# A change to a kernel

A Trainium2 kernel in raw Bass. Each change is traced through the code before it is run; then its result is given, and at the end why.

## The inputs

From the reference program:

~~~python
kernel_name = 'mk_seq_postln_d1_jaxref_r8_254fb9'
_drawn_inputs = setup_inputs
def setup_inputs(seed: int=0):
    np.random.seed(seed)
    _w = jnp.asarray
    def _L0_attn_setup():
        import jax, jax.numpy as jnp
        import numpy as np
        NUM_HEADS = 16
        HIDDEN = 128
        HEAD = HIDDEN // NUM_HEADS
        key = jax.random.key(seed)
        k1, k2 = jax.random.split(key)
        embeddings = jax.random.normal(k1, (4, 256, HIDDEN), dtype=jnp.float32)
        w_qkv = jax.random.normal(k2, (HIDDEN, 3 * HIDDEN), dtype=jnp.float32) * (1.0 / np.sqrt(HIDDEN))
        return {'embeddings': embeddings, 'w_qkv': w_qkv}
    _L0_attn_in = _L0_attn_setup()
    def _L0_ffn_setup():
        import jax, jax.numpy as jnp
        import numpy as np
        B, S, D = (2, 64, 128)
        E, K, I = (16, 8, 128)
        I_SH = 128
        ROUTE_SCALE = 2.826
        key = jax.random.key(seed)
        ks = jax.random.split(key, 8)
        s = 0.02
        return {'x': jax.random.normal(ks[0], (B, S, D), dtype=jnp.float32), 'gate_w': jax.random.normal(ks[1], (E, D), dtype=jnp.float32) * s, 'expert_bias': jnp.zeros((E,), dtype=jnp.float32), 'w_gate': jax.random.normal(ks[2], (E, I, D), dtype=jnp.float32) * s, 'w_up': jax.random.normal(ks[3], (E, I, D), dtype=jnp.float32) * s, 'w_down': jax.random.normal(ks[4], (E, D, I), dtype=jnp.float32) * s, 'shared_gate_w': jax.random.normal(ks[5], (I_SH, D), dtype=jnp.float32) * s, 'shared_up_w': jax.random.normal(ks[6], (I_SH, D), dtype=jnp.float32) * s, 'shared_down_w': jax.random.normal(ks[7], (D, I_SH), dtype=jnp.float32) * s}
    _L0_ffn_in = _L0_ffn_setup()
    _d = {'L0_attn_embeddings': _L0_attn_in['embeddings'], 'L0_attn_w_qkv': _L0_attn_in['w_qkv'], 'L0_ffn_gate_w': _L0_ffn_in['gate_w'], 'L0_ffn_expert_bias': _L0_ffn_in['expert_bias'], 'L0_ffn_w_gate': _L0_ffn_in['w_gate'], 'L0_ffn_w_up': _L0_ffn_in['w_up'], 'L0_ffn_w_down': _L0_ffn_in['w_down'], 'L0_ffn_shared_gate_w': _L0_ffn_in['shared_gate_w'], 'L0_ffn_shared_up_w': _L0_ffn_in['shared_up_w'], 'L0_ffn_shared_down_w': _L0_ffn_in['shared_down_w']}
    _x0 = _d['L0_attn_embeddings']
    _d['L0_attn_embeddings'] = jax.random.normal(jax.random.fold_in(jax.random.key(seed), 1), (8, 512, 128), dtype=_x0.dtype)
    del _x0
    return _d
def setup_inputs(seed=0):
    import zlib
    import numpy as np
    out = dict(_drawn_inputs(seed))
    spreads = {'L0_ffn_expert_bias': (0.0, 0.8)}
    factors = {'L0_ffn_gate_w': 8.0,
     'L0_ffn_w_gate': 8.0,
     'L0_ffn_w_up': 8.0,
     'L0_ffn_w_down': 8.0,
     'L0_ffn_shared_gate_w': 8.0,
     'L0_ffn_shared_up_w': 8.0,
     'L0_ffn_shared_down_w': 8.0}
    for name, (base, spread) in spreads.items():
        noise = np.random.default_rng([zlib.crc32(name.encode()), seed]).standard_normal(out[name].shape)
        drawn = base * np.exp(spread * noise) if base else spread * noise
        out[name] = jnp.asarray(drawn.astype(out[name].dtype))
    for name, factor in factors.items():
        out[name] = (out[name] * factor).astype(out[name].dtype)
    return out
~~~

## The kernel

This version passes the check below. Parts that the changes do not touch are left out, as marked.

~~~python
import math
from contextlib import ExitStack
import concourse.bass as bass
from concourse import mybir
F32 = mybir.dt.float32
F32R = mybir.dt.float32r
ALU = mybir.AluOpType
ACT = mybir.ActivationFunctionType
AX_X = mybir.AxisListType.X
P = 128
BATCHES, SEQ, HIDDEN = 8, 512, 128
HEADS, HEAD = 16, 8
TILES = SEQ // P
GROUP = 4
GROUPS = HEADS // GROUP
# ... lines 16 to 19 left out
AHEAD = 2
UNIT = TILES * GROUP
SCORES = GROUPS * UNIT
# ... lines 23 to 59 left out
def used_in(use, first, last, ahead=False):
# ... lines 61 to 72 left out
def bank_user_before(use, first, last, ahead=False):
# ... lines 74 to 87 left out
EXPERTS, TOP_K = 16, 8
NETS = EXPERTS + 1
# ... lines 90 to 94 left out
DMA = 16
ATT_SCALE = 1.0 / math.sqrt(HIDDEN)
# ... lines 97 to 104 left out
def slot_loads(g, units):
    return DMA * 2 * (units - (g == 0))
def build(nc, x, xT, w_qkv, w_unit, w_nets, w_downs, gate_wT, expert_bias, out):
# ... lines 108 to 111 left out
    out_tiles = out.rearrange("b (t p) d -> p (b t) d", p=P)
    with ExitStack() as whole:
        def keep(name, shape, dt=F32):
            return whole.enter_context(nc.sbuf_tensor(name, shape, dt))
        stream = keep("stream", [P, BATCHES * TILES, HIDDEN])
        nets_high = keep("nets_high", [P, NETS, 2, P], F32R)
        nets_low = keep("nets_low", [P, NETS, 2, P], F32R)
        nets_down = keep("nets_down", [P, NETS, P])
        downs_high = keep("downs_high", [P, SPLITS, P], F32R)
        downs_low = keep("downs_low", [P, SPLITS, P], F32R)
        ident = keep("ident", [P, P])
# ... lines 123 to 150 left out
class RouteState:
    def __init__(self, nc, ctx, combine_rows):
        def sb(name, shape, dt=F32):
            return ctx.enter_context(nc.sbuf_tensor(name, shape, dt))
        def sem(name):
            return ctx.enter_context(nc.semaphore(name))
# ... lines 157 to 161 left out
        self.stats = sb("stats", [P, 2, TILES, 6])
        self.moments = sb("moments", [P, 2, TILES, 2])
        self.shifted = sb("shifted", [P, 2, TILES])
        self.scale = sb("scale", [P, 2, TILES])
        self.table = sb("table", [P, 1])
        self.minus_half = sb("minus_half", [P, TILES])
        self.epsilon = sb("epsilon", [P, TILES])
# ... lines 169 to 189 left out
        self.moments_ready = [sem("moments_in"), sem("moments_out")]
        self.shifted_ready = [sem("shifted_in"), sem("shifted_out")]
        self.scale_ready = [sem("scale_in"), sem("scale_out")]
        self.x1_ready = sem("x1_ready")
        self.x1_kept = sem("x1_kept")
# ... lines 195 to 208 left out
class ContextState:
    def __init__(self, nc, ctx):
# ... lines 211 to 216 left out
        self.ps_turned = ctx.enter_context(nc.psum_tensor("ps_turned", [P, SEQ], F32))
        self.ps_sum = ctx.enter_context(nc.psum_tensor("ps_sum", [P, SEQ], F32))
        self.context_step = ctx.enter_context(nc.semaphore("context_step"))
        self.exp_done = ctx.enter_context(nc.semaphore("exp_done"))
# ... lines 221 to 229 left out
        self.ps_gate = [c.ps_bank[LAST_BANK["first gate", 0]], c.ps_k[1]]
        self.ps_up = [c.ps_bank[LAST_BANK["first up", 0]], c.ps_k[2], c.ps_bank[2]]
        self.ps_y = c.ps_k[0]
# ... lines 233 to 236 left out
    last = pe.matmul(dst[:], nets_high[:, s, j, :], r.x1T_high[:], start=False, stop=False)
    if with_low:
        last = pe.matmul(dst[:], nets_high[:, s, j, :], r.x1T_low[:], start=False, stop=True)
# ... lines 240 to 243 left out
        last = pe.matmul(dst[:, t * P:(t + 1) * P], c.context_T[:, odd, t * P:(t + 1) * P], ident[:],
                         start=True, stop=True)
    last.then_inc(c.turned, 1)
def stage_context(act, c, pair, src, wait_ready):
# ... lines 248 to 251 left out
    act.copy(c.context_raw[:], turned[:, :, :, 0:HEAD + 1]).then_inc(c.staged, 1)
# ... lines 253 to 257 left out
def add_context(pool, c, stream, pair, b, second, wait_added=True):
# ... lines 259 to 261 left out
    for j in range(PAIR):
        pool.tensor_tensor(c.context[:, :, j],
# ... lines 264 to 266 left out
                           ALU.mult).then_inc(c.ready, 1)
    pool.wait_ge(c.ready, PAIR * (pair + 1))
    n = PAIR * GROUP * HEAD
    cols = stream[:, bass.ds(b * TILES, TILES), second * n:(second + 1) * n]
    pool.tensor_tensor(cols, cols, c.context[:].rearrange("p t j h e -> p t (j h e)"),
                       ALU.add).then_inc(c.added, 1)
def take_moments(dve, r, tile, i):
    for t in range(TILES):
        dve.bn_stats(r.stats[:, i, t, :], tile(t))
    dve.drain()
    for t in range(TILES):
        last = dve.bn_aggr(r.moments[:, i, t, :], r.stats[:, i, t, :])
    last.then_inc(r.moments_ready[i], 1)
def take_scale(pool, r, b, i):
    pool.wait_ge(r.moments_ready[i], b + 1)
    pool.tensor_tensor(r.shifted[:, i, :], r.moments[:, i, :, 1], r.epsilon[:], ALU.add
                       ).then_inc(r.shifted_ready[i], 1)
    pool.wait_ge(r.shifted_ready[i], b + 1)
    pool.tensor_tensor(r.scale[:, i, :], r.shifted[:, i, :], r.minus_half[:], ALU.pow
                       ).then_inc(r.scale_ready[i], 1)
def normalise(dve, r, dst, tile, b, i, done):
    dve.wait_ge(r.scale_ready[i], b + 1)
    for t in range(TILES):
        last = dve.tensor_scalar(dst[:, t, :], tile(t), r.moments[:, i, t, 0:1], r.scale[:, i, t:t + 1],
                                 ALU.subtract, ALU.mult)
# ... lines 292 to 294 left out
def normalise_stream(dve, r, stream, b, first):
    if not first:
        dve.wait_ge(r.x1_turned, b)
        dve.wait_ge(r.x1_kept, b)
    normalise(dve, r, r.x1, stream_tile(stream, b), b, 0, r.x1_ready)
def keep_x1(pool, r, stream, b):
    pool.wait_ge(r.x1_ready, b + 1)
    pool.tensor_tensor(stream[:, bass.ds(b * TILES, TILES), :], r.x1[:],
                       r.ones[:].rearrange("p (t d) -> p t d", t=TILES), ALU.mult).then_inc(r.x1_kept, 1)
# ... lines 304 to 306 left out
        last = pe.transpose(dst[:, t * P:(t + 1) * P], r.x1[:, t, :], ident[:])
    last.then_inc(r.x1_turned, 1)
def copy_x1T(act, r, src, b, first):
# ... lines 310 to 313 left out
    act.copy(r.x1T[:], src[:]).then_inc(r.x1T_ready, 1)
def round_x1T(act, r):
    act.copy(r.x1T_high[:], r.x1T[:]).then_inc(r.x1T_highs, 1)
def split_x1T(dve, r, b):
    dve.wait_ge(r.x1T_highs, b + 1)
    dve.tensor_tensor(r.x1T_low[:], r.x1T[:], r.x1T_high[:].bitcast(F32), ALU.subtract
                      ).then_inc(r.x1T_split, 1)
def gate(pe, r, dst, b):
    pe.wait_ge(r.x1T_ready, b + 1)
    for t in range(TILES):
        last = pe.matmul(dst[:, t * EXPERTS:(t + 1) * EXPERTS], r.x1T[:, t * P:(t + 1) * P],
                         r.gate_w[:], start=True, stop=True)
    last.then_inc(r.gates_ready, 1)
def decay_gates(act, r, src, b):
    act.wait_ge(r.gates_ready, b + 1)
    act.activation(r.decay[:].rearrange("p t e -> p (t e)"), src[:, 0:TILES * EXPERTS], ACT.Exp,
                   scale=-1.0).then_inc(r.decayed, 1)
def select_experts(dve, r, b, part):
    if part == 0:
        dve.wait_ge(r.decayed, b + 1)
        dve.tensor_scalar(r.decay1[:], r.decay[:], 1.0, None, ALU.add)
        dve.drain()
        dve.reciprocal(r.score[:], r.decay1[:])
        dve.drain()
        dve.tensor_tensor(r.select[:], r.score[:],
                          r.bias[:].unsqueeze(1).to_broadcast([P, TILES, EXPERTS]), ALU.add)
        dve.drain()
    if part == 1:
        for t in range(TILES):
            dve.max(r.top[:, t, :], r.select[:, t, :])
        dve.drain()
        for t in range(TILES):
            dve.match_replace(r.struck[:, t, :], r.top[:, t, :], r.select[:, t, :], STRUCK)
        dve.drain()
    if part == 2:
        dve.tensor_tensor(r.chosen[:], r.struck[:], r.select[:], ALU.not_equal)
        dve.drain()
        dve.tensor_tensor(r.picked[:], r.chosen[:], r.score[:], ALU.mult)
        dve.drain()
        dve.tensor_reduce(r.total[:], r.picked[:], AX_X, ALU.add)
        dve.drain()
        dve.reciprocal(r.inverse[:], r.total[:])
        dve.drain()
        dve.scalar_tensor_tensor(out=r.combine[:], in0=r.picked[:], scalar=ROUTE_SCALE,
                                 in1=r.inverse[:].unsqueeze(2).to_broadcast([P, TILES, EXPERTS]),
                                 op0=ALU.mult, op1=ALU.mult).then_inc(r.combine_ready, 1)
def turn_combine(pe, r, ident, dst, b):
    pe.wait_ge(r.combine_ready, b + 1)
    for t in range(TILES):
        last = pe.transpose(dst[0:EXPERTS, t * P:(t + 1) * P], r.combine[:, t, :], ident[:])
    last.then_inc(r.combine_turned, 1)
def copy_combine(act, r, src, b, first):
# ... lines 366 to 369 left out
    act.copy(r.combine_T[:], src[0:EXPERTS, :]).then_inc(r.combine_copied, 1)
# ... lines 371 to 374 left out
def load_weights(sp, r, i):
    sp.dma_start(r.weights[:, 4 * i:4 * i + 4, :],
                 r.combine_rows[4 * i:4 * i + 4, :].unsqueeze(0).to_broadcast([P, 4, SEQ])
                 ).then_inc(r.weights_loaded[i], DMA)
def attention(nc, whole, r, c, f, stream, nets_high, nets_low, nets_down, downs_high, downs_low, ident, x_tiles, xT,
              w_qkv, w_unit, w_nets, w_downs, gate_wT, expert_bias, q_rows, k_rows):
    with ExitStack() as ctx:
        def sb(name, shape, dt=F32):
            return ctx.enter_context(nc.sbuf_tensor(name, shape, dt))
        def sem(name):
            return whole.enter_context(nc.semaphore(name))
        q_aug = sb("q_aug", [P, GROUPS, SEQ], F32R)
        k_aug = sb("k_aug", [P, GROUPS, SEQ], F32R)
        v_ones = sb("v_ones", [P, GROUPS, TILES, GROUP, 32])
        probs = sb("probs", [P, TILES, GROUP, SEQ])
        xT_sb = sb("xT_sb", [P, SEQ])
        w_sb = sb("w_sb", [P, 3 * HIDDEN])
        w_unit_sb = sb("w_unit_sb", [P, 2, P])
        unit_high = sb("unit_high", [P, 2, SEQ], F32R)
        unit_part = sb("unit_part", [P, 2, SEQ])
# ... lines 395 to 397 left out
        qk_raw = sb("qk_raw", [P, 2, SEQ])
        qk_high = sb("qk_high", [P, 2, SEQ], F32R)
        qk_low = sb("qk_low", [P, 2, SEQ], F32R)
# ... lines 401 to 405 left out
        ps_bank = c.ps_bank + [c.ps_turned]
# ... lines 407 to 428 left out
        stream_loaded = [sem(f"stream_loaded{part}") for part in range(GROUPS)]
# ... lines 430 to 442 left out
        slot_loaded = [sem(f"slot_loaded{g}") for g in range(GROUPS)]
# ... lines 444 to 456 left out
        def sync(sp):
            def load_xT(column):
                sp.dma_start(xT_sb[:], xT[:, bass.ds(column, SEQ)]).then_inc(xT_loaded, DMA)
            def load_slot(g):
                sp.dma_start(k_aug[:, g, :].bitcast(F32),
                             k_rows[g * GROUP:(g + 1) * GROUP].rearrange("h r s -> (h r) s")
                             ).then_inc(slot_loaded[g], DMA)
                sp.dma_start(q_aug[:, g, :].bitcast(F32),
                             q_rows[g * GROUP:(g + 1) * GROUP].rearrange("h r s -> (h r) s")
                             ).then_inc(slot_loaded[g], DMA)
# ... lines 467 to 486 left out
            def load_stream(part):
                n = BATCHES * TILES // GROUPS
                sp.dma_start(stream[:, part * n:(part + 1) * n, :], x_tiles[:, part * n:(part + 1) * n, :]
                             ).then_inc(stream_loaded[part], DMA)
            def load_consts():
                sp.dma_start(r.gate_w[:], gate_wT).then_inc(r.consts_loaded, DMA)
                sp.dma_start(r.bias[:], expert_bias.unsqueeze(0).to_broadcast([P, EXPERTS])
                             ).then_inc(r.consts_loaded, DMA)
                sp.dma_start(nets_down[:].rearrange("p n d -> p (n d)"), w_downs).then_inc(r.downs_loaded, DMA)
            def body(b, first=False, last=False):
                for g in range(GROUPS):
                    u = GROUPS * b + g
                    if g == 0 and not last:
                        column = (b + 1) * SEQ
# ... lines 501 to 504 left out
                    if not last or g == 0:
                        if not (first and g == 0):
                            sp.wait_ge(scores_k, UNIT * u)
                        if g > 0:
                            sp.wait_ge(rows_written, 6 * DMA * (b + 2))
                        load_slot((g + 3) % GROUPS)
                    if not last or g < GROUPS - 1:
                        spread_shift(u + 1, (g + 1) % GROUPS)
# ... lines 513 to 516 left out
                    if g == 0 and not last:
                        sp.wait_ge(slot_loaded[3], slot_loads(3, b + 1))
# ... lines 519 to 532 left out
            with sp.Fori(1, BATCHES - 1) as b:
                body(b)
            body(BATCHES - 1, last=True)
# ... lines 536 to 538 left out
        def gpsimd(pool):
            def place_v(u, g):
                at = V_COLUMN[g % PAIR]
                pool.tensor_tensor(v_ones[:, g, :, :, at:at + HEAD],
# ... lines 543 to 545 left out
                                   ALU.mult).then_inc(v_placed, 1)
            def split_shift(u):
                pool.wait_ge(shift_staged, u + 1)
                pool.wait_ge(shift_loaded, 2 * DMA * u)
                pool.tensor_tensor(shift[:, 0, :], shift_raw[:], r.ones[0:GROUP * TILES, 0:P], ALU.mult
                                   ).then_inc(shift_high, 1)
                pool.wait_ge(shift_high, u + 1)
                pool.tensor_tensor(shift[:, 1, :], shift_raw[:], shift[:, 0, :].bitcast(F32), ALU.subtract
                                   ).then_inc(shift_split, 1)
            def split_qk(b, i):
                pool.wait_ge(qk_staged, 2 * (b - 1) + i + 1)
                pool.wait_ge(rows_written, 6 * DMA * b)
                pool.tensor_tensor(qk_high[:, i, :], qk_raw[:, i, :], r.ones[:], ALU.mult
                                   ).then_inc(qk_highs, 1)
                pool.wait_ge(qk_highs, 2 * b + i + 1)
                pool.tensor_tensor(qk_low[:, i, :], qk_raw[:, i, :], qk_high[:, i, :].bitcast(F32), ALU.subtract
# ... lines 562 to 564 left out
            def split_net(e):
# ... lines 566 to 568 left out
                pool.tensor_tensor(high, net_raw[:], r.ones[:, 0:2 * P], ALU.mult).then_inc(net_high, 1)
                pool.wait_ge(net_high, e + 1)
                pool.tensor_tensor(low, net_raw[:], high.bitcast(F32), ALU.subtract).then_inc(net_split, 1)
                pool.wait_ge(net_split, e + 1)
            def split_downs():
                odd = nets_down[:, 1:, :].rearrange("p (j two) d -> p j two d", two=2)[:, :, 0, :]
                ones = r.ones[:, 0:P].unsqueeze(1).to_broadcast([P, SPLITS, P])
                pool.wait_ge(r.downs_loaded, DMA)
                pool.tensor_tensor(downs_high[:], odd, ones, ALU.mult).then_inc(r.downs_high_made, 1)
                pool.wait_ge(r.downs_high_made, 1)
                pool.tensor_tensor(downs_low[:], odd, downs_high[:].bitcast(F32), ALU.subtract
                                   ).then_inc(r.downs_split, 1)
            def body(b, first=False, last=False):
                for g in range(GROUPS):
                    u = GROUPS * b + g
                    if not (last and g == GROUPS - 1):
                        split_shift(u + 1)
                    if not (first and g == 0) and not (last and g > 0):
                        pool.wait_ge(context_step, 4 * u)
                        pool.wait_ge(v_staged, b + 1 if g == 0 else b + 2)
                        place_v(u + 3, (g + 3) % GROUPS)
# ... lines 590 to 592 left out
                    if last and g == 2:
                        take_scale(pool, r, 0, 0)
                        keep_x1(pool, r, stream, 0)
                    if g == 2 and not first:
                        for loaded in stream_loaded[1:]:
                            pool.wait_ge(loaded, DMA)
                        add_context(pool, c, stream, 2 * b - 1, b - 1, 1)
                    if g == 3:
                        if first:
                            pool.wait_ge(stream_loaded[0], DMA)
                        add_context(pool, c, stream, 2 * b, b, 0, not first)
# ... lines 604 to 611 left out
                    elif last and g < 2:
                        split_net(NETS - 2 + g)
                        if g == 0:
                            load_net(NETS - 1)
            pool.memset(ident[:], 0.0).then_inc(ident_zeroed, 1)
            pool.wait_ge(ident_zeroed, 1)
            pool.affine_select(out=ident[:], in_=ident[:], compare_op=ALU.not_equal, fill=1.0,
# ... lines 619 to 621 left out
            for g in range(GROUPS):
# ... lines 623 to 625 left out
            pool.memset(r.minus_half[:], -0.5).then_inc(r.consts_set, 1)
            pool.memset(r.epsilon[:], EPS).then_inc(r.consts_set, 1)
            pool.wait_ge(v_pads_set, 1 + GROUPS)
            pool.wait_ge(r.consts_set, 3)
            pool.wait_ge(v_staged, 1)
            for g in range(GROUPS):
# ... lines 632 to 634 left out
            with pool.Fori(1, BATCHES - 1) as b:
                body(b)
            body(BATCHES - 1, last=True)
        def scalar(act):
            def copy_context(pair, odd, first):
# ... lines 640 to 642 left out
                act.copy(c.context_T[:, odd, :], ps_ctx[:]).then_inc(c.copied, 1)
            def stage_shift(u, src):
                act.wait_ge(maxima_turned, u + 1)
                act.wait_ge(shift_split, u)
                act.copy(shift_raw[:], src[0:GROUP * TILES, 0:P]).then_inc(shift_staged, 1)
            def first_shift(src):
                act.wait_ge(maxima_turned, 1)
                act.copy(shift_raw[:], src[0:GROUP * TILES, 0:P]).then_inc(shift_staged, 1)
                act.copy(shift[:, 0, :], src[0:GROUP * TILES, 0:P]).then_inc(shift_high, 1)
            def stage_qk(b, i, src):
                act.wait_ge(qk_projected, 2 * b + i + 1)
                act.wait_ge(qk_split, 2 * (b - 1) + i + 1)
                act.copy(qk_raw[:, i, :], src[:]).then_inc(qk_staged, 1)
            def first_unit_high(i, src):
                act.wait_ge(unit_projected, i + 1)
                act.copy(unit_high[:, i, :], src[:]).then_inc(unit_highs, 1)
            def first_qk(i, src):
                act.wait_ge(qk_projected, i + 1)
                act.copy(qk_high[:, i, :], src[:]).then_inc(qk_highs, 1)
            def stage_v(b, src, first):
                act.wait_ge(v_projected, b + 1)
                if not first:
                    act.wait_ge(v_placed, GROUPS * b)
                act.copy(v_stage[:].rearrange("p t d -> p (t d)"), src[:]).then_inc(v_staged, 1)
            def body(b, first=False, last=False):
                for g in range(GROUPS):
                    u = GROUPS * b + g
                    for t in range(TILES):
                        for h in range(GROUP):
                            i = UNIT * g + 4 * t + h
                            if h == 0 and not (first and g == 0):
                                act.wait_ge(context_step, TILES * (u - 1) + t + 1)
                            act.wait_ge(scores_k, SCORES * b + i + 1)
                            act.activation(probs[:, t, h, :], score_slot(i, last)[:], ACT.Exp,
                                           scale=ATT_SCALE).then_inc(exp_done, 1)
# ... lines 678 to 709 left out
            with act.Fori(1, BATCHES - 1) as b:
                body(b)
            body(BATCHES - 1, last=True)
        def vector(dve):
            def take_maximum(u, b, i, parity, wait_turned):
                if wait_turned:
                    dve.wait_ge(maxima_turned, u - 1)
                dve.wait_ge(scores_q, SCORES * b + i + 1)
                h, t = q_head_tile(i)
                dve.tensor_reduce(maxima[:, parity, TILES * h + t:TILES * h + t + 1],
                                  bank("q", (i - UNIT * AHEAD) % SCORES)[:],
                                  AX_X, ALU.max).then_inc(scores_q_used, 1)
            def first_shift_low():
                dve.wait_ge(shift_high, 1)
                dve.tensor_tensor(shift[:, 1, :], shift_raw[:],
                                  shift[:, 0, :].bitcast(F32), ALU.subtract).then_inc(shift_split, 1)
            def first_qk_low(i, src):
                dve.wait_ge(qk_highs, i + 1)
                dve.tensor_tensor(qk_low[:, i, :], src[:], qk_high[:, i, :].bitcast(F32),
                                  ALU.subtract).then_inc(qk_split, 1)
            def take_row_kinds():
                dve.wait_ge(ident_set, 1)
                dve.tensor_reduce(row_kind[:], ident[:].rearrange("p (h r d) -> p r h d", h=GROUP, r=ROWS // HEAD),
                                  mybir.AxisListType.XY, ALU.add).then_inc(row_kinds, 1)
                dve.wait_ge(row_kinds, 1)
                dve.tensor_scalar(high_sign[:], row_kind[:], -2.0, 1.0, ALU.mult, ALU.add).then_inc(row_signs, 1)
                dve.memset(pad_value[:, 0:1], 0.0).then_inc(row_signs, 1)
                dve.tensor_scalar(pad_value[:, 1:2], row_kind[:, 3:4], -1.0, None, ALU.mult).then_inc(row_signs, 1)
                dve.wait_ge(row_signs, 3)
            def first_unit_rows(i, src, rows):
                low = 1 + i
                dve.wait_ge(unit_highs, i + 1)
                dve.tensor_scalar(unit_part[:, i, :], unit_high[:, i, :].bitcast(F32), high_sign[:, low:low + 1],
                                  pad_value[:, i:i + 1], ALU.mult, ALU.add).then_inc(unit_parts, 1)
                dve.wait_ge(unit_parts, i + 1)
                dve.scalar_tensor_tensor(rows[:, 0, :], src[:], row_kind[:, low:low + 1], unit_part[:, i, :],
                                         ALU.mult, ALU.add).then_inc(unit_rows, 1)
            def body(b, first=False, last=False):
                for g in range(GROUPS):
                    u = GROUPS * b + g
                    maxima_of_next = not last or g < AHEAD
                    for i in range(UNIT):
                        if maxima_of_next:
                            take_maximum(u + AHEAD, b, UNIT * (g + AHEAD) + i, g % 2, i == 0)
                        at = UNIT * g + i
                        if at == 32 and last:
                            take_moments(dve, r, stream_tile(stream, 0), 0)
                            normalise_stream(dve, r, stream, 0, True)
# ... lines 758 to 772 left out
            for u in range(AHEAD):
                for i in range(UNIT):
                    take_maximum(u, 0, UNIT * u + i, u, False)
# ... lines 776 to 780 left out
            with dve.Fori(1, BATCHES - 1) as b:
                body(b)
            body(BATCHES - 1, last=True)
        def tensor(pe):
            def score_q(i):
                g = i // UNIT
                h, t = q_head_tile(i)
                rows = slice(h * ROWS, (h + 1) * ROWS)
                return pe.matmul(bank("q", (i - UNIT * AHEAD) % SCORES)[:], q_aug[rows, g, t * P:(t + 1) * P],
                                 k_aug[rows, g, :], start=True, stop=True).then_inc(scores_q, 1)
            def score_k(i, last):
                g, t, h = i // UNIT, i // 4 % 4, i % 4
                rows = slice(h * ROWS, (h + 1) * ROWS)
                return pe.matmul(score_slot(i, last)[:], k_aug[rows, g, t * P:(t + 1) * P], q_aug[rows, g, :],
                                 start=True, stop=True).then_inc(scores_k, 1)
            def weigh_values(u, g, t, pairs_before):
                pe.wait_ge(exp_done, UNIT * u + GROUP * (t + 1))
# ... lines 798 to 807 left out
            def wait_bank(use, b, first=False, last=False, ahead=False):
                user = bank_user_before(use, first, last, ahead)
                if user is None:
                    return
                (what, n), ago = user
                b = b - ago
                if what == "q":
                    pe.wait_ge(scores_q_used, SCORES * b + n + UNIT * AHEAD + 1)
                if what == "max":
                    pe.wait_ge(shift_staged, GROUPS * b + n + 2)
                if what == "context":
                    pe.wait_ge(c.staged, 2 * b + n)
                if what == "qk":
                    pe.wait_ge(qk_staged, 2 * b + n + 1)
                if what == "v":
                    pe.wait_ge(v_staged, b + 2)
            def turn_maxima(u, parity, dst):
                pe.wait_ge(scores_q_used, UNIT * (u + 1))
                pe.transpose(dst[0:GROUP * TILES, 0:P], maxima[:, parity, :], ident[:]
                             ).then_inc(maxima_turned, 1)
            def project_qk(i, dst):
                return pe.matmul(dst[:], w_sb[:, i * HIDDEN:(i + 1) * HIDDEN], xT_sb[:], start=True, stop=True)
            def keep_busy(dst):
                project_qk(0, dst)
            def project_v(dst):
                for t in range(TILES):
                    last = pe.matmul(dst[:, t * P:(t + 1) * P], xT_sb[:, t * P:(t + 1) * P],
                                     w_sb[:, 2 * HIDDEN:3 * HIDDEN], start=True, stop=True)
                last.then_inc(v_projected, 1)
            def body(b, first=False, last=False):
                for g in range(GROUPS):
                    u = GROUPS * b + g
# ... lines 840 to 850 stand in the diff
                            pe.wait_ge(scores_q_used, UNITS * UNIT)
                        else:
                            before = slot_user_before(i, last)
# ... lines 854 to 859 stand in the diff
                            if last:
                                keep_busy(bank("qk", part))
                            else:
                                pe.wait_ge(xT_loaded, DMA * (b + 2))
                                project_qk(part, bank("qk", part)).then_inc(qk_projected, 1)
                        if i == V_AFTER:
                            wait_bank(("v", 0), b, first, last)
                            if last:
                                keep_busy(bank("v", 0))
                            else:
                                project_v(bank("v", 0))
                        if i == X1_AFTER and last:
                            pe.wait_ge(shift_staged, UNITS)
                            turn_x1(pe, r, ident, small_bank(last, "x1", 0), 0)
                        if i == CONTEXT_AFTER[0] and not first:
                            wait_bank(("context", 0), b, first, last)
                            turn_context(pe, c, ident, 2 * b - 1, 1, small_bank(last, "context", 0))
                        if i == CONTEXT_AFTER[1]:
# ... lines 878 to 881 left out
                            turn_context(pe, c, ident, 2 * b, 0, small_bank(last, "context", 1))
# ... lines 883 to 886 left out
                        if i == FIRST_GATE_AFTER and last:
                            pe.wait_ge(r.decayed, 1)
                            pe.wait_ge(r.x1T_split, 1)
                            net_products(pe, nets_high, nets_low, r, 0, 0, f.ps_gate[0]).then_inc(f.gate_ready, 1)
                        if i == LAST_COMBINE_AFTER and last:
                            pe.wait_ge(c.staged, 2 * b + 1)
                            turn_combine(pe, r, ident, small_bank(last, "combine", 0), 0)
                        if i + SCORES == WEIGH_AFTER[-1] and not first:
                            weigh_values(GROUPS * b - 1, GROUPS - 1, TILES - 1, None)
                        if last and i == SCORES - 2:
                            continue
                        if last and i == SCORES - 1:
                            weigh_values(UNITS - 1, GROUPS - 1, TILES - 2, 2 * b + 1)
                            pe.wait_ge(r.combine_copied, 1)
                            net_products(pe, nets_high, nets_low, r, 0, 1, f.ps_up[0]).then_inc(f.up_ready, 1)
                        if i in WEIGH_AFTER:
                            of, t = divmod(WEIGH_AFTER.index(i), TILES)
                            weigh_values(GROUPS * b + of, of, t, None if first and of < PAIR else 2 * b + of // PAIR)
# ... lines 905 to 920 left out
            for u in range(AHEAD):
                if u == 0:
                    pe.wait_ge(unit_rows, 2)
                else:
                    pe.wait_ge(slot_loaded[u], slot_loads(u, 1))
                for i in range(UNIT * u, UNIT * (u + 1)):
                    wait_bank(("q", i + UNIT * AHEAD), -1, ahead=True)
                    score_q(i)
                    if i == UNIT + 2:
# ... lines 930 to 932 left out
            with pe.Fori(1, BATCHES - 1) as b:
                body(b)
            body(BATCHES - 1, last=True)
            weigh_values(UNITS - 1, GROUPS - 1, TILES - 1, None)
        return Programs(sync, gpsimd, scalar, vector, tensor)
def feed_forward(nc, whole, r, c, f, stream, nets_high, nets_low, nets_down, downs_high, downs_low, ident,
                 out_tiles):
    STEPS = NETS + 1
    LAG = 4
    RING = 6
    LAST = NETS - 1
    def before(s, ring):
        n = s - ring
# ... lines 946 to 951 stand in the diff
    with ExitStack() as ctx:
        def sb(name, shape, dt=F32):
            return ctx.enter_context(nc.sbuf_tensor(name, shape, dt))
        def sem(name):
            return whole.enter_context(nc.semaphore(name))
        silu = sb("silu", [P, UP_RING, SEQ])
        gated = sb("gated", [P, UP_RING, SEQ])
        hidden = sb("hidden", [P, RING, SEQ])
        yT = sb("yT", [P, SEQ])
        y_sum = sb("y_sum", [P, TILES, HIDDEN])
        result = sb("result", [P, TILES, HIDDEN])
        hidden_high = sb("hidden_high", [P, SPLIT_RING, SEQ], F32R)
        hidden_low = sb("hidden_low", [P, SPLIT_RING, SEQ], F32R)
# ... lines 965 to 970 stand in the diff
        hidden_done = sem("hidden_done")
        hidden_highs = sem("hidden_highs")
        hidden_split = sem("hidden_split")
        down_done = sem("down_done")
        y_copied = sem("y_copied")
        y_turned = sem("y_turned")
        y_summed = sem("y_summed")
        result_ready = sem("result_ready")
        stored = sem("stored")
        LN_IN, TURN_X1, COPY_X1T, GATE, ROUTE, TURN_COMBINE, COPY_COMBINE = 1, 5, 5, 6, 7, 14, 14
        COPY_Y, TURN_Y, SUM_Y, LN_OUT = 3, 5, 6, 13
        def sync(sp):
            def store(b):
                tile = b * TILES if isinstance(b, int) else sp.snap(b * TILES)
                sp.wait_ge(result_ready, b + 1)
                sp.dma_start(out_tiles[:, bass.ds(tile, TILES), :], result[:]).then_inc(stored, DMA)
            def body(b, first=False, last=False):
                if not first:
                    store(b - 1)
                if not last:
                    write_combine(sp, r, b + 1)
                    for i in range(4):
                        sp.wait_ge(hidden_done, EXPERTS * b + 4 * (i + 1))
                        load_weights(sp, r, i)
            body(0, first=True)
# ... lines 996 to 1003 stand in the diff
                    if 1 <= s <= LAST:
                        e = s - 1
                        if e % 4 == 0:
                            pool.wait_ge(r.weights_loaded[e // 4], DMA * (b + 1))
                        pool.wait_ge(gated_done, NETS * b + s + 1)
                        db, n = before(s, RING)
                        if not (first and db < 0):
                            pool.wait_ge(down_done, NETS * (b + db) + n + 1)
                        pool.tensor_tensor(hidden[:, s % RING, :], gated[:, s % UP_RING, :], r.weights[:, e, :],
                                           ALU.mult).then_inc(hidden_done, 1)
                    if s == LN_IN and not last:
                        take_scale(pool, r, b + 1, 0)
                    if s == LN_IN + 2 and not last:
                        keep_x1(pool, r, stream, b + 1)
                    if s == SUM_Y + 1 and not first:
                        take_scale(pool, r, b - 1, 1)
                    if s == 3 and first:
                        add_context(pool, c, stream, 2 * BATCHES - 1, BATCHES - 1, 1)
            body(0, first=True)
# ... lines 1023 to 1030 stand in the diff
            def round_hidden(b, n, first):
                j = n // 2
                act.wait_ge(hidden_done, EXPERTS * b + n)
                if j >= SPLIT_RING:
                    act.wait_ge(down_done, NETS * b + n - 2 * SPLIT_RING + 1)
                elif not first:
                    act.wait_ge(down_done, NETS * (b - 1) + n + 2 * (SPLITS - SPLIT_RING) + 1)
                act.copy(hidden_high[:, j % SPLIT_RING, :], hidden[:, n % RING, :]).then_inc(hidden_highs, 1)
            def body(b, first=False, last=False):
                for s in range(STEPS):
                    if s <= LAST:
                        if s == 0 and first:
                            act.activation(r.table[:], r.minus_half[:, 0:1], ACT.Silu)
                        act.wait_ge(gate_ready, NETS * b + s + 1)
                        db, n = before(s, UP_RING)
                        if not (first and db < 0):
                            act.wait_ge(gated_done, NETS * (b + db) + n + 1)
                        if s == 0 and first:
                            act.wait_ge(c.context_step, TILES * UNITS)
                        act.activation(silu[:, s % UP_RING, :], ps_gate[s % 2][:], ACT.Silu).then_inc(silu_done, 1)
                        if s == 0 and first:
                            act.copy(c.context_T[:, 1, :], c.ps_sum[:]).then_inc(c.copied, 1)
                    if s == 2 and first:
                        stage_context(act, c, 2 * BATCHES - 1, c.ps_turned, True)
                    if s == STEPS - 1 and not last:
                        act.wait_ge(up_ready, NETS * (b + 1))
                        if not first:
                            act.wait_ge(stored, DMA * b)
                        round_x1T(act, r)
                    if splits(s):
                        round_hidden(b, s - 2, first)
                    if s == COPY_Y and not first:
                        copy_y(b - 1)
                    if s == COPY_X1T and not last:
                        copy_x1T(act, r, ps_route, b + 1, False)
                    if s == COPY_COMBINE and not last:
                        copy_combine(act, r, ps_route, b + 1, False)
                    if s == GATE + 1 and not last:
                        decay_gates(act, r, ps_route, b + 1)
            body(0, first=True)
# ... lines 1071 to 1077 stand in the diff
                dve.wait_ge(r.x1_kept, b + 1)
                dve.tensor_tensor(y_sum[:], ps_out[:].rearrange("p (t d) -> p t d", t=TILES),
                                  stream[:, bass.ds(b * TILES, TILES), :], ALU.add).then_inc(y_summed, 1)
                dve.drain()
                take_moments(dve, r, lambda t: y_sum[:, t, :], 1)
            def finish(b):
                normalise(dve, r, result, lambda t: y_sum[:, t, :], b, 1, result_ready)
            def split_hidden(b, n):
                j = n // 2
                dve.wait_ge(hidden_highs, SPLITS * b + j + 1)
                dve.tensor_tensor(hidden_low[:, j % SPLIT_RING, :], hidden[:, n % RING, :],
                                  hidden_high[:, j % SPLIT_RING, :].bitcast(F32), ALU.subtract
                                  ).then_inc(hidden_split, 1)
            def gate_up(b, s, first):
                dve.wait_ge(silu_done, NETS * b + s + 1)
                dve.wait_ge(up_ready, NETS * b + s + 1)
                if s == 0:
                    db, n = before(0, RING)
                    if not first:
                        dve.wait_ge(down_done, NETS * (b + db) + n + 1)
                    dst = hidden[:, 0, :]
                else:
                    db, n = before(s, UP_RING)
                    if n > 0 and not (first and db < 0):
                        dve.wait_ge(hidden_done, EXPERTS * (b + db) + n)
                    dst = gated[:, s % UP_RING, :]
                dve.tensor_tensor(dst, silu[:, s % UP_RING, :], ps_up[s % UP_RING][:], ALU.mult).then_inc(gated_done, 1)
            def body(b, first=False, last=False):
                for s in range(STEPS):
                    if s <= LAST:
                        gate_up(b, s, first)
                    if s == 2 and first:
                        invert_context(dve, c, 2 * BATCHES - 1, True)
                    if s == STEPS - 1 and not last:
# ... lines 1112 to 1114 left out
                    if s == LN_IN - 1 and not last:
                        take_moments(dve, r, stream_tile(stream, b + 1), 0)
                    if s == LN_IN + 1 and not last:
                        normalise_stream(dve, r, stream, b + 1, False)
                    if s in (ROUTE, ROUTE + 2, ROUTE + 4) and not last:
                        select_experts(dve, r, b + 1, (s - ROUTE) // 2)
                    if s == SUM_Y and not first:
                        sum_y(b - 1)
                    if s == LN_OUT and not first:
                        finish(b - 1)
            body(0, first=True)
# ... lines 1126 to 1134 stand in the diff
                    return
                if s == 0:
                    pe.wait_ge(r.x1T_highs, b + 1)
                if s in (1, 2) and first:
                    pe.wait_ge(c.exp_done, SCORES * BATCHES - (2 if s == 2 else 3))
                db, n = before(s, 2)
                if not (first and db < 0):
                    pe.wait_ge(silu_done, NETS * (b + db) + n + 1)
                def low_weights(j, dst):
                    pe.matmul(dst[:], nets_low[:, s, j, :], r.x1T_high[:], start=True, stop=False)
                def high_weights(j, dst, x, stop):
                    return pe.matmul(dst[:], nets_high[:, s, j, :], x[:], start=False, stop=stop)
                ps_g, ps_u = ps_gate[s % 2], ps_up[s % UP_RING]
# ... lines 1148 to 1152 left out
                if not (first and db < 0):
                    pe.wait_ge(gated_done, NETS * (b + db) + n + 1)
# ... lines 1155 to 1160 left out
            def down(b, n, first):
                if n == 0:
                    pe.wait_ge(gated_done, NETS * b + 1)
                    if not first:
                        pe.wait_ge(y_copied, b)
                elif n % 2 == 1:
# ... lines 1167 to 1169 left out
                    pe.matmul(ps_y[:], downs_low[:, j, :], high, start=False, stop=False)
                    pe.matmul(ps_y[:], downs_high[:, j, :], high, start=False, stop=False)
                    pe.wait_ge(hidden_split, SPLITS * b + j + 1)
                    pe.matmul(ps_y[:], downs_high[:, j, :], low, start=False, stop=False).then_inc(down_done, 1)
                    return
                else:
                    pe.wait_ge(hidden_done, EXPERTS * b + n)
                pe.matmul(ps_y[:], nets_down[:, n, :], hidden[:, n % RING, :],
                          start=n == 0, stop=n == LAST).then_inc(down_done, 1)
            def turn_y(b):
                pe.wait_ge(y_copied, b + 1)
                for t in range(TILES):
                    last = pe.transpose(ps_out[:, t * P:(t + 1) * P], yT[:, t * P:(t + 1) * P], ident[:])
                last.then_inc(y_turned, 1)
            def body(b, first=False, last=False):
                for s in range(STEPS):
                    if s <= LAST:
                        gate_up(b, s, first)
                    if s == 2 and first:
                        pe.wait_ge(c.exp_done, SCORES * BATCHES)
                        turn_context(pe, c, ident, 2 * BATCHES - 1, 1, c.ps_turned)
                    if s >= LAG:
                        down(b, s - LAG, first)
                    elif s < LAG - 1 and not first:
                        down(b - 1, s + STEPS - LAG, False)
                    if s == TURN_X1 and not last:
                        pe.wait_ge(r.combine_copied, b + 1)
                        turn_x1(pe, r, ident, ps_route, b + 1)
                    if s == TURN_Y and not first:
                        turn_y(b - 1)
                    if s == GATE and not last:
                        gate(pe, r, ps_route, b + 1)
                    if s == TURN_COMBINE and not last:
                        turn_combine(pe, r, ident, ps_route, b + 1)
            pe.wait_ge(r.downs_loaded, DMA)
            pe.wait_ge(r.downs_split, 1)
            body(0, first=True)
            with pe.Fori(1, BATCHES - 1) as b:
                body(b)
# ... lines 1209 to 1215 stand in the diff
    import concourse.bacc as bacc
    from concourse.bass_utils import run_bass_kernel_spmd
    def array(name):
        return np.asarray(inputs[name])
    def first_unit(w):
        rows = np.zeros((P, 2, GROUP, ROWS // HEAD, HEAD), w.dtype)
        rows[:, :, :, :SHIFT_ROW // HEAD] = w.reshape(P, 3, HEADS, 1, HEAD)[:, :2, :GROUP]
        return rows
    x = array("L0_attn_embeddings")
    gates = np.concatenate([array("L0_ffn_shared_gate_w")[None], array("L0_ffn_w_gate")]).transpose(2, 0, 1)
# ... lines 1226 to 1245 left out
~~~

## The check

Each version is built for the chip and then run in the instruction-level simulator with its race detector on. The run must end, and the outputs must be finite and agree with the reference within bounds. A version can fail by a data race, a semaphore race, a deadlock, NaN or inf, wrong values, a read of memory that it has not written, or a refusal by the build. The simulator fills memory that was never written with NaN and refuses most reads of bytes that still belong to an earlier tile. The race detector takes semaphore waits and drains, with what follows from them, as order. Queue order serves between TensorE's matmuls and transposes, except in the row-tile case below; on another engine it does not order a compute instruction's write after an earlier compute instruction's read, whatever the distance. It also counts as data races, when nothing orders them, two engines on one PSUM bank and 32-partition quadrant, reads included; two matmuls from different row tiles of one tiling mode into one bank and quadrant; and two Pool instructions in which different Q7 cores both read or both write the same 16 partitions, the cores being counted from each operand's start partition. A wait on an engine's compute instruction covers its earlier compute instructions. Most reads of SBUF or PSUM bytes last written under another tensor's name are refused, padding included.

## Change 1, to the kernel above

~~~diff
--- before.py
+++ after.py
@@ -840,11 +840,6 @@
                     maxima_of_next = not last or g < AHEAD
                     g_next = (g + AHEAD) % GROUPS
                     for i in range(UNIT * g, UNIT * (g + 1)):
-                        if maxima_of_next:
-                            if i == UNIT * g:
-                                pe.wait_ge(slot_loaded[g_next], slot_loads(g_next, b + 1 + (g + AHEAD) // GROUPS))
-                            wait_bank(("q", i), b, first, last)
-                            score_q((i + UNIT * AHEAD) % SCORES)
                         if i == UNIT * g:
                             pe.wait_ge(shift_loaded, 2 * DMA * (u + 1))
                         if last and i - TAIL - len(ps_k) in (0, 1):
@@ -854,6 +849,11 @@
                             if not first or before >= 0:
                                 pe.wait_ge(exp_done, SCORES * b + before + 1)
                         score_k(i, last)
+                        if maxima_of_next:
+                            if i == UNIT * g:
+                                pe.wait_ge(slot_loaded[g_next], slot_loads(g_next, b + 1 + (g + AHEAD) // GROUPS))
+                            wait_bank(("q", i), b, first, last)
+                            score_q((i + UNIT * AHEAD) % SCORES)
                         if i in QK_AFTER:
                             part = QK_AFTER.index(i)
                             wait_bank(("qk", part), b, first, last)
@@ -946,6 +946,10 @@
         while n < 0 and n + STEPS > LAST:
             n -= ring
         return (0, n) if n >= 0 else (-1, n + STEPS)
+    def half_tiles(half):
+        return range(TILES // 2 * half, TILES // 2 * (half + 1))
+    def half_cols(half):
+        return slice(SEQ // 2 * half, SEQ // 2 * (half + 1))
     def splits(s):
         n = s - 2
         return n > 0 and n % 2 == 1
@@ -965,6 +969,7 @@
         ps_gate, ps_up, ps_y = f.ps_gate, f.ps_up, f.ps_y
         ps_route = c.ps_sum
         ps_out = c.ps_turned
+        ps_last = [c.ps_turned, f.ps_gate[0]]
         gate_ready, up_ready = f.gate_ready, f.up_ready
         silu_done = sem("silu_done")
         gated_done = sem("gated_done")
@@ -996,8 +1001,12 @@
             with sp.Fori(1, BATCHES - 1) as b:
                 body(b)
             body(BATCHES - 1, last=True)
-            store(BATCHES - 1)
-            sp.wait_ge(stored, DMA * BATCHES)
+            for half in range(2):
+                tile = (BATCHES - 1) * TILES + TILES // 2 * half
+                sp.wait_ge(result_ready, BATCHES + half)
+                sp.dma_start(out_tiles[:, tile:tile + TILES // 2, :], result[:, TILES // 2 * half:TILES // 2 * (half + 1), :]
+                             ).then_inc(stored, DMA)
+            sp.wait_ge(stored, DMA * (BATCHES + 1))
         def gpsimd(pool):
             def body(b, first=False, last=False):
                 for s in range(STEPS):
@@ -1023,8 +1032,20 @@
             with pool.Fori(1, BATCHES - 1) as b:
                 body(b)
             body(BATCHES - 1, last=True)
-            take_scale(pool, r, BATCHES - 1, 1)
+            for half in range(2):
+                tiles = slice(TILES // 2 * half, TILES // 2 * (half + 1))
+                pool.wait_ge(r.moments_ready[1], BATCHES + half)
+                pool.tensor_tensor(r.shifted[:, 1, tiles], r.moments[:, 1, tiles, 1], r.epsilon[:, tiles], ALU.add
+                                   ).then_inc(r.shifted_ready[1], 1)
+                pool.wait_ge(r.shifted_ready[1], BATCHES + half)
+                pool.tensor_tensor(r.scale[:, 1, tiles], r.shifted[:, 1, tiles], r.minus_half[:, tiles], ALU.pow
+                                   ).then_inc(r.scale_ready[1], 1)
         def scalar(act):
+            def copy_last_y():
+                act.wait_ge(down_done, NETS * BATCHES)
+                for half in range(2):
+                    cols = half_cols(half)
+                    act.copy(yT[:, cols], ps_y[:, cols]).then_inc(y_copied, 1)
             def copy_y(b):
                 act.wait_ge(down_done, NETS * (b + 1))
                 act.copy(yT[:], ps_y[:]).then_inc(y_copied, 1)
@@ -1071,7 +1092,7 @@
             with act.Fori(1, BATCHES - 1) as b:
                 body(b)
             body(BATCHES - 1, last=True)
-            copy_y(BATCHES - 1)
+            copy_last_y()
         def vector(dve):
             def sum_y(b):
                 dve.wait_ge(y_turned, b + 1)
@@ -1126,9 +1147,27 @@
             with dve.Fori(1, BATCHES - 1) as b:
                 body(b)
             body(BATCHES - 1, last=True)
-            sum_y(BATCHES - 1)
+            dve.wait_ge(r.x1_kept, BATCHES)
+            for half in range(2):
+                tiles = half_tiles(half)
+                dve.wait_ge(y_turned, BATCHES + half)
+                for t in tiles:
+                    dve.tensor_tensor(y_sum[:, t, :], ps_last[half][:, t * P:(t + 1) * P],
+                                      stream[:, (BATCHES - 1) * TILES + t, :], ALU.add)
+                dve.drain()
+                for t in tiles:
+                    dve.bn_stats(r.stats[:, 1, t, :], y_sum[:, t, :])
+                dve.drain()
+                for t in tiles:
+                    last = dve.bn_aggr(r.moments[:, 1, t, :], r.stats[:, 1, t, :])
+                last.then_inc(r.moments_ready[1], 1)
             dve.wait_ge(stored, DMA * (BATCHES - 1))
-            finish(BATCHES - 1)
+            for half in range(2):
+                dve.wait_ge(r.scale_ready[1], BATCHES + half)
+                for t in half_tiles(half):
+                    last = dve.tensor_scalar(result[:, t, :], y_sum[:, t, :], r.moments[:, 1, t, 0:1],
+                                             r.scale[:, 1, t:t + 1], ALU.subtract, ALU.mult)
+                last.then_inc(result_ready, 1)
         def tensor(pe):
             def gate_up(b, s, first):
                 if s == 0 and first:
@@ -1209,7 +1248,11 @@
             body(BATCHES - 1, last=True)
             for n in range(STEPS - LAG, NETS):
                 down(BATCHES - 1, n, False)
-            turn_y(BATCHES - 1)
+            for half in range(2):
+                pe.wait_ge(y_copied, BATCHES + half)
+                for t in half_tiles(half):
+                    last = pe.transpose(ps_last[half][:, t * P:(t + 1) * P], yT[:, t * P:(t + 1) * P], ident[:])
+                last.then_inc(y_turned, 1)
         return Programs(sync, gpsimd, scalar, vector, tensor)
 def kernel(**inputs):
     import numpy as np
~~~

### Trace

1. The hunks.
- H1/H2 (PE, attention): the block with the `slot_loaded[g_next]` wait, `wait_bank(("q", i))` and `score_q` moves from before `score_k(i, last)` to after it.
- H3: adds `half_tiles` and `half_cols`.
- H4: `ps_last = [c.ps_turned, f.ps_gate[0]]`.
- H5 (SP): the last store becomes two DMAs. Touches `result_ready`, `stored`.
- H6 (Pool): the last `take_scale` runs in halves. Touches `moments_ready[1]`, `shifted_ready[1]`, `scale_ready[1]`.
- H7/H8 (ACT): `copy_last_y` makes two copies of `ps_y` into `yT`. Touches `y_copied`.
- H9 (DVE): the last `sum_y` and `finish` run in halves and read `ps_last`.
- H10 (PE): the last `turn_y` runs in halves into `ps_last[half]`.

2. H1/H2: does `score_k` lose a wait for its operands?
- `score_k(i)` reads `k_aug[rows, g]` and `q_aug[rows, g]` of the current group g. The moved wait names `g_next = (g + 2) % 4`.
- Slot g of batch b was waited for two units earlier. For b=0, g=2 it was waited at g=0, i=0. For b=1, g=0 it was waited at b=0, g=2 with `slot_loads(0, 2)` = 32·(2−1) = 32.
- For b=0, g=0 and g=1, the prologue waits on `unit_rows` ≥ 2 and `slot_loaded[1]`.
- The `shift_loaded` wait still stands before the first `score_k` of each unit. The operands stay ordered.

3. Slot overwrite.
- SP runs `sp.wait_ge(scores_k, UNIT * u)` before `load_slot((g + 3) % GROUPS)`, which is slot g−1.
- The `score_q` reads of that slot belong to unit u−3. They are issued well before the last `score_k` of unit u−1, and a wait on a PE instruction covers its earlier ones.
- `spread_shift(u + 1, ...)` is left out. It is fed by `shift_split`, which follows `turn_maxima` and `scores_q_used` ≥ UNIT·(u+1), so it comes after the reads of `score_q`.

4. Deadlock from the swap?
- `score_k(i)` waits on `exp_done` for an earlier score and on `shift_loaded` ≥ 32(u+1).
- The shift of unit u comes from maxima whose `score_q` ran in unit u−2, already issued.
- The waits in front of ACT's exps (`scores_k`, `context_step`) do not name `score_q(i)`.
- `score_k` now issues one step earlier, and nothing it waits on depends on the `score_q` that it overtakes. No cycle forms.

5. Banks and row tiles under the swap.
- `score_q` and `score_k` use row tiles, `rows = slice(h * ROWS, ...)`.
- `score_q` keeps its own `wait_bank`. `score_k` keeps its own `exp_done` wait.
- In `wait_bank` the users are "q", "max", "context", "qk" and "v". None of them is a k score, so outside the tail the two streams use separate bank sets.
- The order of `score_q(i)` against the later blocks of the same i (qk, v, context) is unchanged, since it still precedes them.
- In the last batch the tail borrows banks after `pe.wait_ge(scores_q_used, UNITS * UNIT)`. With `last`, `score_q` runs only for g < 2, so i < 32. Its final maximum makes the count 512 = 32·16, so the wait can be met only once i=31's `score_q` is issued.
- `TAIL`, `score_slot` and `bank` are left out. A tail index of 31 or below would already block in the passing order for any i < 31.

6. The y chain, counts before the tail. Bodies 1..7 each handle b−1, so `y_copied`, `y_turned`, `moments_ready[1]`, `shifted_ready[1]`, `scale_ready[1]` and `result_ready` each stand at 7.
- Half 0 brings each to 8 and half 1 brings each to 9. The waits are `BATCHES + half` = 8 and 9. Each increment comes from one engine.
- `down_done` ends at 17·8 = 136 = `NETS * BATCHES`.
- DVE order is: sums and moments for both halves, then the normalisations. Pool needs only the moments, so no cycle forms.

7. `copy_last_y`.
- It writes `yT` columns 0:256 and 256:512. The earlier reader is `turn_y(6)` on PE at s=5 of body 7, which `down_done` ≥ 136 covers.
- ACT alone touches `ps_y` at this point, because PE's downs are finished.
- PE's half-0 transposes read `yT[:, 0:256]` while ACT writes 256:512. These are disjoint SBUF bytes.

8. `ps_last[0]` = `ps_turned`, columns 0:256.
- The previous reader is DVE's `sum_y(6)` at s=6 of body 7.
- Chain: DVE's `gate_up(7, 16)` increments `gated_done`, Pool's product increments `hidden_done` to 128, PE's `down(7, 16)` waits `EXPERTS * b + n` = 128, and the transposes come after. The write is ordered after that read.

9. `ps_last[1]` = `ps_gate[0]`, columns 256:512 (t = 2, 3).
- The Trainium skill, PSUM — Partial Sum Buffer, states that two engines on one bank and quadrant collide even at different addresses. PE's half 1 may overlap DVE's half-0 reads, so the two must be different banks.
- `ps_gate[0]` is `c.ps_bank[LAST_BANK["first gate", 0]]` on the context's own list, and `ps_turned` is appended only in attention's local `ps_bank`. The existing loop also reads `ps_gate[0]` on ACT while `ps_out` is in use. The banks differ.
- The last earlier user is ACT's Silu at s=16 (16 % 2 = 0). The chain runs `silu_done` 136 → DVE `gate_up` → `gated_done` → `hidden_done` 128 → PE. ACT's own `y_copied` increments also come after that Silu.
- It is not `ps_y`, which is `ps_k[0]`. So ACT's half-1 copy and PE's half-0 transposes are on different banks.
- DVE reads exactly the columns just written, under the same tensor name.

10. DVE's own hazards.
- `y_sum` writes follow `finish(6)` reads of `y_sum` and `moments` at s=13 on the same queue, and queue order does not count here.
- `y_turned` ≥ 8 follows, through step 8's chain, a `gated_done` increment of DVE at s=16, which covers `finish(6)`.
- Drains separate add → `bn_stats` → `bn_aggr`. Half 1 writes tiles 2 and 3 only, disjoint from half 0's.
- `tensor_scalar` reads `moments` after `scale_ready[1]`, which follows `moments_ready[1]`.
- Each add has one PSUM input, which is legal. `x1_kept` ≥ 8 covers the stream tiles 28..31.
- `stored` ≥ 112 precedes the writes to `result`.

11. Pool.
- The four instructions cover all 128 partitions from partition 0, so each core keeps its own 16 partitions.
- Half-0 add → pow is ordered by `shifted_ready`. Half 1's add writes columns 2:4 of `shifted` while half 0's pow reads columns 0:2, and it does not touch `scale`, which the pow writes.
- The write to `scale` after DVE's `finish(6)` read is ordered by `moments_ready[1]` ≥ 8.

12. `stored` with two DMAs in flight.
- The Trainium skill, DMA: Bandwidth & Descriptors, warns that a partial wait on a shared semaphore can pass early.
- The wait at 112 is passed by DVE before `result_ready` reaches 8, so neither new DMA can contribute to it.
- The only later wait is the full 144 = 16·9.
- The destinations are tiles 28:30 and 30:32, which are disjoint. DVE's half-1 writes touch `result[:, 2:4]` while the first DMA reads `result[:, 0:2]`.

13. Weighing. No fault follows from the printed lines. The riskiest new access in the tail is the transpose into `ps_gate[0]`, closed by `pe.wait_ge(y_copied, BATCHES + half)`. The reordered `score_k` rests on its own `exp_done` and `shift_loaded` waits, with the bank maps unseen. The forecast is a pass.

Verdict before the run: it passes the check (chance of passing: 80 in 100).

### Result

The version passed the check.

## Why change 1 passed

A near version failed with a data race:

~~~text
PsumBankConflict: PSUM bank conflict (core 0): Activation READ(ps_k0) and the earlier PE WRITE(ps_k0) both use PSUM bank 3, partitions 0-31, and nothing orders them: the earlier instruction is PE instruction #2896 and engine Activation is only synchronized with PE instructions through #2895.
Prior Instruction I-5335 :  PE Matmult out=[dt.float32@ps_k0_set+256:[[512, 128], [1, 256]]] in=[dt.float32@hidden_set+2304:[[3072, 128], [1, 256]], dt.float32@nets_down_set+2048:[[2176, 128], [1, 128]]] start_tensor_calc=False stop_tensor_calc=True tile_size=(128, 128) tile_position=(0, 0)  update:S[half_done]++1
[cut]
~~~

From that version to this one:

~~~diff
--- before.py
+++ after.py
@@ -970,4 +970,5 @@
         ps_route = c.ps_sum
         ps_out = c.ps_turned
+        ps_last = [c.ps_turned, f.ps_gate[0]]
         gate_ready, up_ready = f.gate_ready, f.up_ready
         silu_done = sem("silu_done")
@@ -977,5 +978,4 @@
         hidden_split = sem("hidden_split")
         down_done = sem("down_done")
-        half_done = sem("half_done")
         y_copied = sem("y_copied")
         y_turned = sem("y_turned")
@@ -1043,7 +1043,7 @@
         def scalar(act):
             def copy_last_y():
+                act.wait_ge(down_done, NETS * BATCHES)
                 for half in range(2):
                     cols = half_cols(half)
-                    act.wait_ge(half_done, half + 1)
                     act.copy(yT[:, cols], ps_y[:, cols]).then_inc(y_copied, 1)
             def copy_y(b):
@@ -1153,5 +1153,5 @@
                 dve.wait_ge(y_turned, BATCHES + half)
                 for t in tiles:
-                    dve.tensor_tensor(y_sum[:, t, :], ps_out[:, t * P:(t + 1) * P],
+                    dve.tensor_tensor(y_sum[:, t, :], ps_last[half][:, t * P:(t + 1) * P],
                                       stream[:, (BATCHES - 1) * TILES + t, :], ALU.add)
                 dve.drain()
@@ -1247,15 +1247,10 @@
                 body(b)
             body(BATCHES - 1, last=True)
-            for n in range(STEPS - LAG, LAST):
+            for n in range(STEPS - LAG, NETS):
                 down(BATCHES - 1, n, False)
-            pe.wait_ge(hidden_done, EXPERTS * BATCHES)
-            for half in range(2):
-                cols = half_cols(half)
-                pe.matmul(ps_y[:, cols], nets_down[:, LAST, :], hidden[:, LAST % RING, cols],
-                          start=False, stop=True).then_inc(half_done, 1)
             for half in range(2):
                 pe.wait_ge(y_copied, BATCHES + half)
                 for t in half_tiles(half):
-                    last = pe.transpose(ps_out[:, t * P:(t + 1) * P], yT[:, t * P:(t + 1) * P], ident[:])
+                    last = pe.transpose(ps_last[half][:, t * P:(t + 1) * P], yT[:, t * P:(t + 1) * P], ident[:])
                 last.then_inc(y_turned, 1)
         return Programs(sync, gpsimd, scalar, vector, tensor)
~~~

The tail could most easily break where halves of one PSUM bank pass between engines. The deciding rule is in the Trainium skill, PSUM — Partial Sum Buffer: two engines on one bank and 32-partition quadrant collide even on disjoint columns. The message applies the same rule.

`copy_last_y` opens with `act.wait_ge(down_done, NETS * BATCHES)`, which is 17·8 = 136, the last full-width `down`. Both half copies read `ps_y` (`ps_k[0]`) after PE has finished with it.

The near version split the last down matmul into halves and waited `act.wait_ge(half_done, half + 1)`. I-5335 writes `ps_k0_set+256`, 256 columns, and increments `half_done`, so it is the second half, PE #2896. ACT was synchronised through #2895 only, so the read is likely the first copy, columns 0:256 of bank 3: other bytes, same bank. The copy line stands in both versions; the wait at 136 is what protects it here.

The transposes have the same exposure. `ps_last[half]` sends half 1 to `f.ps_gate[0]`, away from DVE's half-0 reads of `c.ps_turned`. The near version transposes both halves into `ps_out`, which would likely conflict too, but the message as printed does not report it.

The pass is a simulator result and settles nothing about the chip.

The trace in hindsight. The forecast was right. The arguments of steps 3 and 9 each contain a slip.

Step 7 decided it: `down_done` ≥ 136 leaves ACT alone on `ps_y`. Step 9 applied the bank rule to `ps_last`, though step 13 ranked that transpose riskiest, while the near version broke at the `ps_y` read.

Step 9 argued the half-0 transposes from `ps_gate[0]`; they target `ps_turned`, also not `ps_k[0]`. Step 3 gave `spread_shift(u + 1, ...)` the count UNIT·(u+1), which is the wait of `turn_maxima` for unit u; for unit u+1 that wait is UNIT·(u+2), and this larger count covers the `score_q` reads of that slot.

Among the steps resting on left-out lines are 3 (`spread_shift`), 4 (part of ACT's `body`), 5 (`bank`, `score_slot`, `TAIL`; separate banks were inferred from the users in `wait_bank`), 6 (the increment of `result_ready` in `normalise`) and 9 (`LAST_BANK`). Step 5 left a tail wait at exactly i=31 open. The run settles, for the simulator, that the swap neither deadlocks nor races on a bank.

To carry over. When a tail is split into column halves to overlap engines, check each PSUM read against every write another engine may still make to that bank. Either order the two, for instance by a wait for the last write to the whole bank, or give each half its own bank.
